# LSTM recurrence: split PSUM gate sums into per-product slots added by VectorE, merge the h_hi/h_lo operand, move cell state to its own PSUM bank, and re-home the gate-broadcast bank

A Trainium2 kernel in raw Bass, reviewed for correctness before it was run.

## The reference

~~~python
import numpy as np
import jax
import jax.numpy as jnp
def _softmax(x, axis=-1):
    return jax.nn.softmax(x, axis=axis)
def _gelu(x):
    return jax.nn.gelu(x, approximate=True)
def _silu(x):
    return jax.nn.silu(x)
def _sigmoid(x):
    return jax.nn.sigmoid(x)
def _layernorm(x, axis=-1, eps=1e-05):
    m = jnp.mean(x, axis=axis, keepdims=True)
    v = jnp.var(x, axis=axis, keepdims=True)
    return (x - m) / jnp.sqrt(v + eps)
def _scatter_add(tgt, idx, src, axis=0):
    return tgt.at[idx].add(src)
def _segment_sum(src, seg, n):
    return jax.ops.segment_sum(src, seg, n)
kernel_name = 'mk_cond_resid_d2_seqx_r4_da0455'
def setup_inputs(seed: int=0):
    np.random.seed(seed)
    _w = jnp.asarray
    def _rec_inputs():
        import jax
        import jax.numpy as jnp
        _rk = jax.random.key(seed)
        x = -0.000125 + 0.9999 * jax.random.normal(jax.random.fold_in(_rk, 1), (2, 1024, 256), jnp.float32)
        _lenS = 1024 - jax.random.randint(jax.random.fold_in(_rk, 7), (2,), 0, max(1, 1024 // 4) + 1, jnp.int32)
        _lenS2 = 1024 - jax.random.randint(jax.random.fold_in(_rk, 8), (2,), 0, max(1, 1024 // 4) + 1, jnp.int32)
        cond_1024 = -0.00493535 + 1.00056 * jax.random.normal(jax.random.fold_in(_rk, 11), (2, 256), jnp.float32)
        return (x, cond_1024)
    x, cond_1024 = _rec_inputs()
    def _L0_cond_setup():
        import jax, jax.numpy as jnp
        import numpy as np
        import math
        N, T, D, H = (64, 128, 256, 256)
        key = jax.random.key(seed)
        k1, k2, k3, k4 = jax.random.split(key, 4)
        x = jax.random.normal(k1, (N, T, D), dtype=jnp.float32)
        h0 = jax.random.normal(k2, (N, H), dtype=jnp.float32)
        Wx = jax.random.normal(k3, (D, 4 * H), dtype=jnp.float32) / math.sqrt(D)
        Wh = jax.random.normal(k4, (H, 4 * H), dtype=jnp.float32) / math.sqrt(H)
        b = jnp.zeros((4 * H,), dtype=jnp.float32)
        return {'x': x, 'h0': h0, 'Wx': Wx, 'Wh': Wh, 'b': b}
    _L0_cond_all = _L0_cond_setup()
    _L0_cond_in = {k: v for k, v in _L0_cond_all.items() if k in ('Wx', 'Wh', 'b')}
    del _L0_cond_all
    def _L1_cond_setup():
        import jax, jax.numpy as jnp
        import numpy as np
        D_MODEL = 256
        D_FF = 1024
        N_EXPERTS = 8
        TOP_K = 2
        N_SHARED = 2
        B, T = (4, 512)
        key = jax.random.key(seed)
        ks = jax.random.split(key, 9)
        Hs = D_FF // 2
        Hr = D_FF // 4
        inp = {'x': jax.random.normal(ks[0], (B, T, D_MODEL), dtype=jnp.float32), 't_emb': jax.random.normal(ks[1], (B, D_MODEL), dtype=jnp.float32), 'W_router': 0.01 * jax.random.normal(ks[2], (N_EXPERTS, 2 * D_MODEL), dtype=jnp.float32), 'router_bias': jnp.zeros((N_EXPERTS,), dtype=jnp.float32), 's_w1': 0.02 * jax.random.normal(ks[3], (N_SHARED, Hs, D_MODEL), dtype=jnp.float32), 's_w3': 0.02 * jax.random.normal(ks[4], (N_SHARED, Hs, D_MODEL), dtype=jnp.float32), 's_w2': 0.02 * jax.random.normal(ks[5], (N_SHARED, D_MODEL, Hs), dtype=jnp.float32), 'r_w1': 0.02 * jax.random.normal(ks[6], (N_EXPERTS, Hr, D_MODEL), dtype=jnp.float32), 'r_w2': 0.02 * jax.random.normal(ks[7], (N_EXPERTS, D_MODEL, Hr), dtype=jnp.float32)}
        return inp
    _L1_cond_all = _L1_cond_setup()
    _L1_cond_in = {k: v for k, v in _L1_cond_all.items() if k in ('W_router', 'router_bias', 's_w1', 's_w3', 's_w2', 'r_w1', 'r_w2')}
    del _L1_cond_all
    return {'x': x, 'cond_1024': cond_1024, 'L0_cond_Wx': _L0_cond_in['Wx'], 'L0_cond_Wh': _L0_cond_in['Wh'], 'L0_cond_b': _L0_cond_in['b'], 'L1_cond_W_router': _L1_cond_in['W_router'], 'L1_cond_router_bias': _L1_cond_in['router_bias'], 'L1_cond_s_w1': _L1_cond_in['s_w1'], 'L1_cond_s_w3': _L1_cond_in['s_w3'], 'L1_cond_s_w2': _L1_cond_in['s_w2'], 'L1_cond_r_w1': _L1_cond_in['r_w1'], 'L1_cond_r_w2': _L1_cond_in['r_w2']}
def reference(x, cond_1024, L0_cond_Wx, L0_cond_Wh, L0_cond_b, L1_cond_W_router, L1_cond_router_bias, L1_cond_s_w1, L1_cond_s_w3, L1_cond_s_w2, L1_cond_r_w1, L1_cond_r_w2):
    import jax
    import jax.numpy as jnp
    def _L0_cond_ref(x, h0, Wx, Wh, b):
        import jax, jax.numpy as jnp
        import numpy as np
        import math
        N, T, D, H = (64, 128, 256, 256)
        Hdim = h0.shape[1]
        c0 = jnp.zeros_like(h0)
        xW = jnp.einsum('ntd,dk->tnk', x, Wx) + b
        def step(carry, xw_t):
            prev_h, prev_c = carry
            a = xw_t + prev_h @ Wh
            i = jax.nn.sigmoid(a[:, :Hdim])
            f = jax.nn.sigmoid(a[:, Hdim:2 * Hdim])
            o = jax.nn.sigmoid(a[:, 2 * Hdim:3 * Hdim])
            g = jnp.tanh(a[:, 3 * Hdim:])
            next_c = f * prev_c + i * g
            next_h = o * jnp.tanh(next_c)
            return ((next_h, next_c), next_h)
        _, hs = jax.lax.scan(step, (h0, c0), xW)
        return jnp.transpose(hs, (1, 0, 2))
    def _L1_cond_ref(x, t_emb, W_router, router_bias, s_w1, s_w3, s_w2, r_w1, r_w2):
        import jax, jax.numpy as jnp
        import numpy as np
        D_MODEL = 256
        D_FF = 1024
        N_EXPERTS = 8
        TOP_K = 2
        N_SHARED = 2
        B, T = (4, 512)
        Bn, Tn, C = x.shape
        N = Bn * Tn
        x_flat = x.reshape(N, C)
        t_flat = jnp.broadcast_to(t_emb[:, None, :], (Bn, Tn, C)).reshape(N, C)
        shared_out = jnp.zeros_like(x_flat)
        for e in range(N_SHARED):
            h = jax.nn.silu(x_flat @ s_w1[e].T) * (x_flat @ s_w3[e].T)
            shared_out = shared_out + h @ s_w2[e].T
        shared_out = shared_out / N_SHARED
        router_in = jnp.concatenate([x_flat, t_flat], axis=-1)
        s = jax.nn.sigmoid((router_in @ W_router.T).astype(jnp.float32))
        sel_scores = s + router_bias
        _, topk_idx = jax.lax.top_k(sel_scores, TOP_K)
        s_sel = jnp.take_along_axis(s, topk_idx, axis=1)
        denom = jnp.sum(s_sel, axis=1, keepdims=True)
        gates = jnp.where(denom > 1e-09, s_sel / (denom + 1e-09), 1.0 / TOP_K).astype(x.dtype)
        gates_full = jnp.sum(jax.nn.one_hot(topk_idx, N_EXPERTS, dtype=x.dtype) * gates[..., None], axis=1)
        routed_out = jnp.zeros_like(x_flat)
        for e in range(N_EXPERTS):
            h = jax.nn.gelu(x_flat @ r_w1[e].T, approximate=False)
            routed_out = routed_out + h @ r_w2[e].T * gates_full[:, e:e + 1]
        out = (shared_out + routed_out) / (N_SHARED + TOP_K)
        return out.reshape(Bn, Tn, C)
    x = x + _L0_cond_ref(x, cond_1024, L0_cond_Wx, L0_cond_Wh, L0_cond_b)
    x = x + _L1_cond_ref(x, cond_1024, L1_cond_W_router, L1_cond_router_bias, L1_cond_s_w1, L1_cond_s_w3, L1_cond_s_w2, L1_cond_r_w1, L1_cond_r_w2)
    return x
_drawn_inputs = setup_inputs
def setup_inputs(seed=0):
    import zlib
    import numpy as np
    out = dict(_drawn_inputs(seed))
    spreads = {'L0_cond_b': (0.0, 0.1), 'L1_cond_router_bias': (0.0, 0.737)}
    factors = {'cond_1024': 8.0,
     'L1_cond_W_router': 8.0,
     'L1_cond_s_w1': 8.0,
     'L1_cond_s_w3': 8.0,
     'L1_cond_s_w2': 8.0,
     'L1_cond_r_w1': 5.933,
     'L1_cond_r_w2': 5.759}
    for name, (base, spread) in spreads.items():
        noise = np.random.default_rng([zlib.crc32(name.encode()), seed]).standard_normal(out[name].shape)
        drawn = base * np.exp(spread * noise) if base else spread * noise
        out[name] = jnp.asarray(drawn.astype(out[name].dtype))
    for name, factor in factors.items():
        out[name] = (out[name] * factor).astype(out[name].dtype)
    return out
~~~

## The kernel before

This version passed the check below.

~~~python
from contextlib import ExitStack
import numpy as np
import concourse.bass as bass
from concourse import mybir
ALU = mybir.AluOpType
ACT = mybir.ActivationFunctionType
F32 = mybir.dt.float32
F16 = mybir.dt.float16
U32 = mybir.dt.uint32
AX = mybir.AxisListType
RMAX = bass.bass_isa.ReduceOp.max
P = 128
B, T, D = 2, 1024, 256
KC = D // P
H4 = 4 * D
MC = H4 // P
HC = KC * B
GATES = MC * B
GI, FG, OG = 4 * B, 2 * B, 2 * B
NTOK = B * T
U = 8
BANK = 512
TILE = 512
NT = NTOK // TILE
SUB = TILE // P
NE = 8
FSH = 1024
NQ = FSH // P
HR = 256
S0 = 2.0 ** 20
OWN = 5
def cond_resid_kernel(nc, xT, condT, wx, wh, bT, wr, rb, sw1, sw3, sw2, rw1, rw2, eye, iota, outT):
    with ExitStack() as ctx:
        def sb(name, shape, dt=F32):
            return ctx.enter_context(nc.sbuf_tensor(name, shape, dt))
        def sem(name):
            return ctx.enter_context(nc.semaphore(name))
        gates = ctx.enter_context(nc.psum_tensor("gates", [P, 3 * BANK], F32))
        work = ctx.enter_context(nc.psum_tensor("work", [P, 5 * BANK], F32))
        gi_ps = gates[:, BANK - GI:BANK]
        f_ps = gates[:, BANK:BANK + FG]
        o_ps = gates[:, 2 * BANK:2 * BANK + OG]
        pairs = [gates[:, BANK:3 * BANK], work[:, 0:2 * BANK]]
        acc = work[:, 2 * BANK:4 * BANK]
        gb_ps = work[:, 4 * BANK:5 * BANK]
        x_sb = sb("x_sb", [P, KC, NTOK])
        cond_sb = sb("cond_sb", [P, HC])
        wx_sb = sb("wx_sb", [P, KC, H4])
        wh_sb = sb("wh_sb", [P, KC, H4])
        wh_hi = sb("wh_hi", [P, KC, H4], F16)
        wh_lo = sb("wh_lo", [P, KC, H4], F16)
        b_sb = sb("b_sb", [P, MC])
        xw = sb("xw", [P, (T + 1) * GATES])
        wr_sb = sb("wr_sb", [P, 2 * KC, NE])
        rb_sb = sb("rb_sb", [P, NE])
        sw1_sb = sb("sw1_sb", [P, KC, FSH])
        sw3_sb = sb("sw3_sb", [P, KC, FSH])
        sw2_sb = sb("sw2_sb", [P, NQ, D])
        rw1_sb = sb("rw1_sb", [P, KC, NE * HR])
        rw2_sb = sb("rw2_sb", [P, NE * HR // P, D])
        eye_sb = sb("eye_sb", [P, P])
        iota_sb = sb("iota_sb", [P, NE])
        wmax = sb("wmax", [P, 1])
        wtop = sb("wtop", [P, 1])
        sc = sb("sc", [P, 8])
        half_p, inv_p, w_scale = sc[:, 0:1], sc[:, 1:2], sc[:, 2:3]
        zero16 = sb("zero16", [P, P], F16)
        h_hi = sb("h_hi", [P, HC], F16)
        h_lo = sb("h_lo", [P, HC], F16)
        h32 = sb("h32", [P, U, HC])
        tgi = sb("tgi", [P, GI])
        tf = sb("tf", [P, FG, 2])
        to = sb("to", [P, OG])
        to1 = sb("to1", [P, OG])
        ig2 = sb("ig2", [P, HC])
        add = sb("add", [P, HC, 2])
        cs = sb("cs", [P, HC, 2])
        tc = sb("tc", [P, HC])
        cexp = sb("cexp", [P, KC, P])
        tpart = sb("tpart", [P, NE])
        xt = sb("xt", [P, KC, TILE])
        rt = sb("rt", [P, 10, SUB, NE])
        m8 = sb("m8", [P, SUB, 8])
        i8 = sb("i8", [P, SUB, 8], U32)
        if8 = sb("if8", [P, SUB, 8])
        den = sb("den", [P, 4, SUB])
        gfull = sb("gfull", [P, SUB, NE])
        th = sb("th", [P, 2, 2 * TILE])
        uu = sb("uu", [P, 2, TILE])
        hid = sb("hid", [P, 2, 2 * TILE])
        osb = sb("osb", [P, KC, TILE])
        s_x, s_lw, s_mw = sem("x_loaded"), sem("lstm_weights_loaded"), sem("moe_weights_loaded")
        s_own = sem("vector_step_done")
        s_setup = sem("vector_setup_done")
        s_top = sem("max_over_partitions")
        s_bits = sem("psum_bits_set")
        s_xwp, s_xwc = sem("xw_product"), sem("xw_copied")
        s_hhi, s_hlo = sem("h_hi_ready"), sem("h_lo_ready")
        s_gi, s_f, s_o = sem("gi_summed"), sem("f_summed"), sem("o_summed")
        s_tgi, s_tf, s_to, s_tc = sem("gi_tanh"), sem("f_tanh"), sem("o_tanh"), sem("c_tanh")
        s_c = sem("c_ready")
        s_seq = sem("lstm_done")
        s_xt = sem("tile_copied")
        s_lg, s_lc, s_lt = sem("logits"), sem("logits_clamped"), sem("logits_tanh")
        s_chain = sem("vector_router_done")
        s_gate = sem("gates_ready")
        s_up, s_act, s_hid, s_dn = sem("up_done"), sem("act_done"), sem("hidden_ready"), sem("down_done")
        s_gb, s_acc = sem("gate_broadcast"), sem("tile_summed")
        s_fin, s_st = sem("tile_finished"), sem("tile_stored")
        def take_back(eng, s, n):
            eng.wait_ge(s, n)
            eng.sem_inc(s, -n)
        block = ctx.enter_context(nc.Block())
        @block.sync
        def _(sp):
            for dst, src in ((x_sb, xT), (wx_sb, wx), (b_sb, bT)):
                sp.dma_start(dst[:], src).then_inc(s_x, 16)
            for dst, src in ((wh_sb, wh), (cond_sb, condT)):
                sp.dma_start(dst[:], src).then_inc(s_lw, 16)
            for dst, src in ((wr_sb, wr), (rb_sb, rb), (sw1_sb, sw1), (sw3_sb, sw3), (sw2_sb, sw2),
                             (rw1_sb, rw1), (rw2_sb, rw2), (eye_sb, eye), (iota_sb, iota)):
                sp.dma_start(dst[:], src).then_inc(s_mw, 16)
            with sp.Fori(0, NT) as n:
                sp.sem_inc(s_acc, 1)
                take_back(sp, s_fin, 1)
                sp.dma_start(outT[:, :, bass.ds(n * TILE, TILE)], osb[:]).then_inc(s_st, 16)
                sp.wait_ge(s_st, 16)
                sp.sem_inc(s_st, -16)
        @block.gpsimd
        def _(pool):
            pool.wait_ge(s_setup, 1)
            nc.gpsimd.partition_all_reduce(wtop[:], wmax[:], P, RMAX).then_inc(s_top, 1)
        def silu_or_gelu(k):
            return k < NQ
        @block.scalar
        def _(act):
            nc.scalar.preload_act_table(ACT.Gelu)
            with act.Fori(0, T // U):
                for u in range(U):
                    act.wait_ge(s_gi, u + 1)
                    nc.scalar.activation(tgi[:], gi_ps, ACT.Tanh, scale=0.5 / S0).then_inc(s_tgi, 1)
                    act.wait_ge(s_f, u + 1)
                    nc.scalar.activation(tf[:, :, 1], f_ps, ACT.Tanh, scale=0.5 / S0).then_inc(s_tf, 1)
                    act.wait_ge(s_o, u + 1)
                    nc.scalar.activation(to[:], o_ps, ACT.Tanh, scale=0.5 / S0).then_inc(s_to, 1)
                    act.wait_ge(s_c, u + 1)
                    nc.scalar.activation(tc[:], cs[:, :, 1], ACT.Tanh).then_inc(s_tc, 1)
                for s in (s_gi, s_f, s_o, s_c):
                    take_back(act, s, U)
            with act.Fori(0, NT):
                act.wait_ge(s_lc, 1)
                nc.scalar.activation(rt[:, 1, :, :], rt[:, 0, :, :], ACT.Tanh, scale=-1.0 / 64).then_inc(s_lt, 1)
                for k in range(2 * NQ):
                    act.wait_ge(s_up, k + 1)
                    if k < NQ:
                        nc.scalar.activation(th[:, k % 2, 0:TILE], pairs[k % 2][:, 0:TILE], ACT.Tanh, scale=0.5).then_inc(s_act, 1)
                    else:
                        nc.scalar.activation(th[:, k % 2, :], pairs[k % 2], ACT.Gelu).then_inc(s_act, 1)
                take_back(act, s_up, 2 * NQ)
                take_back(act, s_lc, 1)
        @block.vector
        def _(dve):
            v = nc.vector
            done = [0]
            def link(ins):
                done[0] += 1
                ins.then_inc(s_own, 1)
                dve.wait_ge(s_own, done[0])
            dve.wait_ge(s_lw, 32)
            v.tensor_reduce(wmax[:], wh_sb[:], AX.XY, ALU.max, apply_absolute_value=True).then_inc(s_setup, 1)
            v.memset(zero16[:], 0.0).then_inc(s_setup, 1)
            dve.wait_ge(s_top, 1)
            link(v.tensor_scalar(sc[:, 3:4], wtop[:], 2.0 ** -40, None, ALU.max))
            link(v.tensor_scalar(sc[:, 4:5].bitcast(U32), sc[:, 3:4].bitcast(U32), 0x7F800000, None, ALU.bitwise_and))
            link(v.reciprocal(sc[:, 5:6], sc[:, 4:5]))
            link(v.tensor_scalar(sc[:, 6:7], sc[:, 5:6], 2.0 ** 13, S0, ALU.mult, ALU.min))
            link(v.tensor_scalar(w_scale, sc[:, 6:7], S0 / 2.0 ** 15, None, ALU.max))
            link(v.tensor_scalar(inv_p, w_scale, 1.0 / S0, None, ALU.mult))
            link(v.reciprocal(sc[:, 7:8], inv_p))
            link(v.tensor_scalar(half_p, sc[:, 7:8], 0.5, None, ALU.mult))
            for lo, hi, more in ((0, D, 2.0), (D, H4, 1.0)):
                link(v.tensor_scalar(wh_hi[:, :, lo:hi], wh_sb[:, :, lo:hi], w_scale, more, ALU.mult, ALU.mult))
                link(v.tensor_scalar(xw[:, 0:KC * (hi - lo)].rearrange("p (k n) -> p k n", k=KC), wh_sb[:, :, lo:hi],
                                     w_scale, more, ALU.mult, ALU.mult))
                link(v.tensor_tensor(wh_lo[:, :, lo:hi], xw[:, 0:KC * (hi - lo)].rearrange("p (k n) -> p k n", k=KC),
                                     wh_hi[:, :, lo:hi], ALU.subtract))
            dve.wait_ge(s_x, 48)
            steps = TILE // B
            for n in range(NT):
                for m in range(MC):
                    k = n * MC + m
                    dst = xw[:, n * steps * GATES:(n + 1) * steps * GATES].rearrange("p (t g) -> p t g", g=GATES)
                    dve.wait_ge(s_xwp, k + 1)
                    ins = v.tensor_scalar(dst[:, :, m * B:(m + 1) * B],
                                          work[:, (k % 2) * BANK:(k % 2) * BANK + TILE].rearrange("p (t b) -> p t b", b=B),
                                          b_sb[:, m:m + 1], S0 * (2.0 if m < 2 else 1.0), ALU.add, ALU.mult)
                    ins.then_inc(s_xwc, 1)
            v.memset(xw[:, T * GATES:(T + 1) * GATES], 0.0).then_inc(s_xwc, 1)
            dve.wait_ge(s_xwp, NT * MC + 1)
            dve.wait_ge(s_xwc, NT * MC + 1)
            link(v.tensor_scalar(rt[:, 0, 0:2, :], work[:, 2 * BANK:2 * BANK + GATES], S0, None, ALU.mult))
            link(v.tensor_scalar(rt[:, 0, 0, 0:4], rt[:, 0, 0, 0:4], 2.0, None, ALU.mult))
            link(v.tensor_tensor(xw[:, 0:GATES], xw[:, 0:GATES], rt[:, 0, 0:2, :], ALU.add))
            dve.wait_ge(s_bits, 1)
            v.tensor_copy(gates[:, BANK - GI:BANK + FG], xw[:, 0:GI + FG])
            v.tensor_copy(o_ps, xw[:, GI + FG:GATES])
            link(v.memset(tf[:], 0.0))
            link(v.memset(add[:], 0.0))
            v.memset(h_hi[:], 0.0).then_inc(s_hhi, 1)
            v.memset(h_lo[:], 0.0).then_inc(s_hlo, 1)
            take_back(dve, s_own, done[0])
            with dve.Fori(0, T // U) as it:
                for u in range(U):
                    own = OWN * u
                    dve.wait_ge(s_tgi, u + 1)
                    v.scalar_tensor_tensor(ig2[:], tgi[:, HC:2 * HC], 1.0, tgi[:, 0:HC], ALU.add, ALU.mult).then_inc(s_own, 1)
                    dve.wait_ge(s_own, own + 1)
                    v.scalar_tensor_tensor(add[:, :, 1], ig2[:], 0.5, add[:, :, 0], ALU.mult, ALU.add).then_inc(s_own, 1)
                    dve.wait_ge(s_tf, u + 1)
                    dve.wait_ge(s_own, own + 2)
                    v.tensor_tensor_scan(cs[:].rearrange("p c two -> p (c two)"), tf[:].rearrange("p c two -> p (c two)"),
                                         add[:].rearrange("p c two -> p (c two)"), 0.0, ALU.mult, ALU.add).then_inc(s_c, 1)
                    dve.wait_ge(s_to, u + 1)
                    v.tensor_scalar(to1[:], to[:], 1.0, half_p, ALU.add, ALU.mult).then_inc(s_own, 1)
                    nxt = (it * U + u + 1) * GATES
                    v.tensor_copy(gates[:, BANK - GI:BANK + FG], xw[:, bass.ds(nxt, GI + FG)])
                    v.tensor_copy(o_ps, xw[:, bass.ds(nxt + GI + FG, OG)])
                    dve.wait_ge(s_tc, u + 1)
                    dve.wait_ge(s_own, own + 3)
                    v.tensor_tensor(h_hi[:], to1[:], tc[:], ALU.mult).then_inc(s_hhi, 1)
                    v.tensor_tensor(h32[:, u, :], to1[:], tc[:], ALU.mult).then_inc(s_own, 1)
                    dve.wait_ge(s_own, own + 4)
                    v.tensor_tensor(h_lo[:], h32[:, u, :], h_hi[:], ALU.subtract).then_inc(s_hlo, 1)
                    v.tensor_scalar(add[:, :, 0], cs[:, :, 1], 0.5, None, ALU.mult).then_inc(s_own, 1)
                for k in range(KC):
                    xs = x_sb[:, k, bass.ds(it * (U * B), U * B)].rearrange("p (u b) -> p u b", b=B)
                    v.scalar_tensor_tensor(xs, h32[:, :, k * B:(k + 1) * B], inv_p, xs, ALU.mult, ALU.add).then_inc(s_own, 1)
                for s in (s_tgi, s_tf, s_to, s_tc):
                    take_back(dve, s, U)
                take_back(dve, s_own, OWN * U + KC)
            dve.wait_ge(s_mw, 16 * 9)
            v.tensor_copy(cexp[:].rearrange("p k (t b) -> p k t b", b=B),
                          cond_sb[:].rearrange("p (k o b) -> p k o b", k=KC, o=1).broadcast_to([P, KC, P // B, B])).then_inc(s_seq, 1)
            dve.wait_ge(s_lg, 1)
            v.tensor_copy(tpart[:], gb_ps[:, 0:NE]).then_inc(s_chain, 1)
            take_back(dve, s_chain, 1)
            take_back(dve, s_lg, 1)
            with dve.Fori(0, NT) as n:
                ch = [0]
                def chain(ins):
                    ch[0] += 1
                    ins.then_inc(s_chain, 1)
                    dve.wait_ge(s_chain, ch[0])
                v.tensor_copy(xt[:], x_sb[:, :, bass.ds(n * TILE, TILE)]).then_inc(s_xt, 1)
                dve.wait_ge(s_lg, 1)
                lg, nl, e, num, dn, s, mask, t0, t1, t2 = (rt[:, j] for j in range(10))
                chain(v.tensor_tensor(t0, gb_ps[:, 0:SUB * NE].rearrange("p (s e) -> p s e", e=NE),
                                      tpart[:].rearrange("p (o e) -> p o e", o=1).broadcast_to([P, SUB, NE]), ALU.add))
                v.tensor_scalar(lg, t0, 80.0, -80.0, ALU.min, ALU.max).then_inc(s_lc, 1)
                dve.wait_ge(s_lt, 1)
                chain(v.tensor_scalar(num, nl, 1.0, None, ALU.add))
                chain(v.tensor_scalar(dn, nl, -1.0, 1.0, ALU.mult, ALU.add))
                chain(v.reciprocal(t0, dn))
                chain(v.tensor_tensor(e, num, t0, ALU.mult))
                for a, b in ((t0, e), (e, t0), (t0, e), (e, t0), (t0, e)):
                    chain(v.tensor_tensor(a, b, b, ALU.mult))
                chain(v.tensor_scalar(t1, t0, 1.0, None, ALU.add))
                chain(v.reciprocal(s, t1))
                chain(v.tensor_tensor(t0, s, rb_sb[:].rearrange("p (o e) -> p o e", o=1).broadcast_to([P, SUB, NE]), ALU.add))
                for j in range(SUB):
                    ins = v.max(m8[:, j, :], t0[:, j, :])
                    ins.then_inc(s_chain, 1)
                    ch[0] += 1
                dve.wait_ge(s_chain, ch[0])
                for j in range(SUB):
                    v.max_index(i8[:, j, :], m8[:, j, :], t0[:, j, :]).then_inc(s_chain, 1)
                    ch[0] += 1
                dve.wait_ge(s_chain, ch[0])
                chain(v.tensor_copy(if8[:], i8[:]))
                for j in range(SUB):
                    v.tensor_scalar(t1[:, j, :], iota_sb[:], if8[:, j, 0:1], None, ALU.is_equal).then_inc(s_chain, 1)
                    ch[0] += 1
                dve.wait_ge(s_chain, ch[0])
                for j in range(SUB):
                    v.scalar_tensor_tensor(mask[:, j, :], iota_sb[:], if8[:, j, 1:2], t1[:, j, :],
                                           ALU.is_equal, ALU.add).then_inc(s_chain, 1)
                    ch[0] += 1
                dve.wait_ge(s_chain, ch[0])
                chain(v.tensor_tensor(t0, s, mask, ALU.mult))
                chain(v.tensor_reduce(den[:, 0, :], t0, AX.X, ALU.add))
                chain(v.tensor_scalar(den[:, 1, :], den[:, 0, :], 1e-9, None, ALU.add))
                chain(v.reciprocal(den[:, 2, :], den[:, 1, :]))
                chain(v.tensor_scalar(den[:, 3, :], den[:, 0, :], 1e-9, None, ALU.is_gt))
                chain(v.tensor_tensor(den[:, 2, :], den[:, 2, :], den[:, 3, :], ALU.mult))
                chain(v.tensor_scalar(den[:, 1, :], den[:, 0, :], 1e-9, 0.5, ALU.is_le, ALU.mult))
                for j in range(SUB):
                    v.tensor_scalar(t1[:, j, :], mask[:, j, :], den[:, 1, j:j + 1], None, ALU.mult).then_inc(s_chain, 1)
                    ch[0] += 1
                dve.wait_ge(s_chain, ch[0])
                for j in range(SUB):
                    v.scalar_tensor_tensor(gfull[:, j, :], t0[:, j, :], den[:, 2, j:j + 1], t1[:, j, :],
                                           ALU.mult, ALU.add).then_inc(s_chain, 1)
                    ch[0] += 1
                dve.wait_ge(s_chain, ch[0])
                v.tensor_copy(gfull[:], gfull[:]).then_inc(s_gate, 1)
                for k in range(2 * NQ):
                    dve.wait_ge(s_act, k + 1)
                    if k >= 2:
                        dve.wait_ge(s_dn, k - 1)
                    if k < NQ:
                        chain(v.scalar_tensor_tensor(uu[:, k % 2, :], th[:, k % 2, 0:TILE], 1.0, pairs[k % 2][:, 0:TILE],
                                                     ALU.add, ALU.mult))
                        v.scalar_tensor_tensor(hid[:, k % 2, 0:TILE], uu[:, k % 2, :], 1.0 / 16, pairs[k % 2][:, TILE:2 * TILE],
                                               ALU.mult, ALU.mult).then_inc(s_hid, 1)
                    else:
                        dve.wait_ge(s_gb, k - NQ + 1)
                        gbc = gb_ps.rearrange("p (o t) -> p o t", o=1).broadcast_to([P, 2, TILE])
                        v.scalar_tensor_tensor(hid[:, k % 2, :].rearrange("p (o t) -> p o t", o=2),
                                               th[:, k % 2, :].rearrange("p (o t) -> p o t", o=2), 0.25, gbc,
                                               ALU.mult, ALU.mult).then_inc(s_hid, 1)
                dve.wait_ge(s_dn, 2 * NQ)
                take_back(dve, s_acc, 1)
                v.tensor_tensor(osb[:], acc.rearrange("p (k t) -> p k t", k=KC),
                                x_sb[:, :, bass.ds(n * TILE, TILE)], ALU.add).then_inc(s_fin, 1)
                take_back(dve, s_chain, ch[0])
                take_back(dve, s_lg, 1)
                take_back(dve, s_act, 2 * NQ)
                take_back(dve, s_dn, 2 * NQ)
                take_back(dve, s_gb, NE)
                take_back(dve, s_lt, 1)
        @block.tensor
        def _(pe):
            mm = nc.tensor.matmul
            pe.wait_ge(s_setup, 2)
            for ps, n in ((gi_ps, GI), (f_ps, FG), (o_ps, OG)):
                last = mm(ps, zero16[:], zero16[:, 0:n], start=True, stop=True, skip_group_check=True)
            last.then_inc(s_bits, 1)
            pe.wait_ge(s_x, 48)
            for n in range(NT):
                for m in range(MC):
                    k = n * MC + m
                    if k >= 2:
                        pe.wait_ge(s_xwc, k - 1)
                    for c in range(KC):
                        last = mm(work[:, (k % 2) * BANK:(k % 2) * BANK + TILE], wx_sb[:, c, m * P:(m + 1) * P],
                                  x_sb[:, c, n * TILE:(n + 1) * TILE], start=(c == 0), stop=(c == KC - 1))
                    last.then_inc(s_xwp, 1)
            pe.wait_ge(s_lw, 32)
            for m in range(MC):
                for c in range(KC):
                    last = mm(work[:, 2 * BANK + m * B:2 * BANK + (m + 1) * B], wh_sb[:, c, m * P:(m + 1) * P],
                              cond_sb[:, c * B:(c + 1) * B], start=(c == 0), stop=(c == KC - 1))
            last.then_inc(s_xwp, 1)
            def gate(ps, m0, n, halves):
                for j in range(n):
                    m = m0 + j
                    for c in range(KC):
                        for w, h in halves:
                            last = mm(ps[:, j * B:(j + 1) * B], w[:, c, m * P:(m + 1) * P], h[:, c * B:(c + 1) * B],
                                      start=False, stop=True, skip_group_check=True)
                return last
            with pe.Fori(0, T // U):
                for u in range(U):
                    pe.wait_ge(s_hhi, u + 1)
                    gate(gi_ps, 0, 4, ((wh_lo, h_hi), (wh_hi, h_hi)))
                    pe.wait_ge(s_hlo, u + 1)
                    gate(gi_ps, 0, 4, ((wh_hi, h_lo),)).then_inc(s_gi, 1)
                    gate(f_ps, 4, 2, ((wh_lo, h_hi), (wh_hi, h_hi), (wh_hi, h_lo))).then_inc(s_f, 1)
                    gate(o_ps, 6, 2, ((wh_lo, h_hi), (wh_hi, h_hi), (wh_hi, h_lo))).then_inc(s_o, 1)
                take_back(pe, s_hhi, U)
                take_back(pe, s_hlo, U)
            pe.wait_ge(s_seq, 1)
            pe.wait_ge(s_mw, 16 * 9)
            for c in range(KC):
                last = mm(gb_ps[:, 0:NE], cexp[:, c, :], wr_sb[:, KC + c, :], start=(c == 0), stop=(c == KC - 1))
            last.then_inc(s_lg, 1)
            def up(k):
                if k >= 2:
                    pe.wait_ge(s_hid, k - 1)
                for half in range(2):
                    w, at = ((sw1_sb if half == 0 else sw3_sb), k * P) if k < NQ else (rw1_sb, (k - NQ) * HR + half * P)
                    for c in range(KC):
                        last = mm(pairs[k % 2][:, half * TILE:(half + 1) * TILE], w[:, c, at:at + P], xt[:, c, :],
                                  start=(c == 0), stop=(c == KC - 1))
                last.then_inc(s_up, 1)
            def spread(e):
                pe.wait_ge(s_hid, NQ + e)
                for j in range(SUB):
                    last = mm(gb_ps[:, j * P:(j + 1) * P], gfull[:, j, e:e + 1].broadcast_to([P, P]), eye_sb[:],
                              start=True, stop=True)
                last.then_inc(s_gb, 1)
            def down(k):
                pe.wait_ge(s_hid, k + 1)
                halves = 1 if k < NQ else 2
                for half in range(halves):
                    w = sw2_sb[:, k, :] if k < NQ else rw2_sb[:, (k - NQ) * 2 + half, :]
                    for c in range(KC):
                        last = mm(acc[:, c * TILE:(c + 1) * TILE], w[:, c * P:(c + 1) * P],
                                  hid[:, k % 2, half * TILE:(half + 1) * TILE], start=(k == 0), stop=(k == 2 * NQ - 1 and half == 1),
                                  skip_group_check=True)
                last.then_inc(s_dn, 1)
            with pe.Fori(0, NT):
                pe.wait_ge(s_xt, 1)
                for j in range(SUB):
                    for c in range(KC):
                        last = mm(gb_ps[:, j * NE:(j + 1) * NE], xt[:, c, j * P:(j + 1) * P], wr_sb[:, c, :],
                                  start=(c == 0), stop=(c == KC - 1))
                last.then_inc(s_lg, 1)
                up(0)
                for k in range(1, 2 * NQ):
                    up(k)
                    if k == NQ:
                        pe.wait_ge(s_gate, 1)
                    if k >= NQ:
                        spread(k - NQ)
                    down(k - 1)
                down(2 * NQ - 1)
                take_back(pe, s_xt, 1)
                take_back(pe, s_hid, 2 * NQ)
                take_back(pe, s_gate, 1)
def kernel(x, cond_1024, L0_cond_Wx, L0_cond_Wh, L0_cond_b, L1_cond_W_router, L1_cond_router_bias,
           L1_cond_s_w1, L1_cond_s_w3, L1_cond_s_w2, L1_cond_r_w1, L1_cond_r_w2):
    import concourse.bacc as bacc
    from concourse.bass_utils import run_bass_kernel_spmd
    def rows(a):
        a = np.asarray(a)
        return np.ascontiguousarray(a.reshape(a.shape[0] // P, P, -1).transpose(1, 0, 2))
    def gate_order(a):
        a = np.asarray(a)
        return np.concatenate([a[..., 3 * D:], a[..., :3 * D]], axis=-1)
    s_w1, s_w3, s_w2, r_w1, r_w2 = (np.asarray(a) for a in (L1_cond_s_w1, L1_cond_s_w3, L1_cond_s_w2, L1_cond_r_w1, L1_cond_r_w2))
    arrays = {
        "xT": rows(np.asarray(x).transpose(2, 1, 0).reshape(D, NTOK)),
        "condT": rows(np.asarray(cond_1024).T).reshape(P, HC),
        "wx": rows(gate_order(L0_cond_Wx)),
        "wh": rows(gate_order(L0_cond_Wh)),
        "bT": np.ascontiguousarray(gate_order(L0_cond_b).reshape(MC, P).T),
        "wr": rows(np.asarray(L1_cond_W_router).T),
        "rb": np.ascontiguousarray(np.broadcast_to(np.asarray(L1_cond_router_bias), (P, NE))),
        "sw1": rows(s_w1.reshape(FSH, D).T),
        "sw3": rows(s_w3.reshape(FSH, D).T),
        "sw2": rows(s_w2.transpose(0, 2, 1).reshape(FSH, D)),
        "rw1": rows(r_w1.reshape(NE * HR, D).T),
        "rw2": rows(r_w2.transpose(0, 2, 1).reshape(NE * HR, D)),
        "eye": np.eye(P, dtype=np.float32),
        "iota": np.ascontiguousarray(np.broadcast_to(np.arange(NE, dtype=np.float32), (P, NE))),
    }
    nc = bacc.Bacc("TRN2", target_bir_lowering=False, num_devices=1)
    args = [nc.dram_tensor(n, a.shape, mybir.dt.from_np(a.dtype), kind="ExternalInput").ap() for n, a in arrays.items()]
    args.append(nc.dram_tensor("outT", (P, KC, NTOK), F32, kind="ExternalOutput").ap())
    cond_resid_kernel(nc, *args)
    r = run_bass_kernel_spmd(nc, [arrays], core_ids=[0])
    got = r.results[0]["outT"]
    return np.ascontiguousarray(got.transpose(1, 0, 2).reshape(D, T, B).transpose(2, 1, 0))
~~~

## The change

The change shortens the recurrent step. `h_hi` and `h_lo` become one tile `hh`, so each `wh_hi` weight block is used once with four moving columns, and every gate column gets three PSUM slots: `wh_hi·h_hi`, the cross terms, and the input projection. VectorE adds the slots with `tensor_reduce`, so PE no longer accumulates onto engine-seeded data and the bit-setting matmuls go away. The cell update becomes one three-element scan per cell holding 2c, with its small operands in a separate PSUM bank `state`, and `gb_ps` moves into bank 0 of `gates` to make room.

~~~diff
--- before.py
+++ after.py
@@ -16,8 +16,9 @@
 MC = H4 // P
 HC = KC * B
 GATES = MC * B
 GI, FG, OG = 4 * B, 2 * B, 2 * B
+PARTS = 3
 NTOK = B * T
 U = 8
 BANK = 512
 TILE = 512
@@ -27,23 +28,30 @@
 FSH = 1024
 NQ = FSH // P
 HR = 256
 S0 = 2.0 ** 20
-OWN = 5
+OWN = 4
 def cond_resid_kernel(nc, xT, condT, wx, wh, bT, wr, rb, sw1, sw3, sw2, rw1, rw2, eye, iota, outT):
     with ExitStack() as ctx:
         def sb(name, shape, dt=F32):
             return ctx.enter_context(nc.sbuf_tensor(name, shape, dt))
         def sem(name):
             return ctx.enter_context(nc.semaphore(name))
         gates = ctx.enter_context(nc.psum_tensor("gates", [P, 3 * BANK], F32))
-        work = ctx.enter_context(nc.psum_tensor("work", [P, 5 * BANK], F32))
-        gi_ps = gates[:, BANK - GI:BANK]
-        f_ps = gates[:, BANK:BANK + FG]
-        o_ps = gates[:, 2 * BANK:2 * BANK + OG]
+        work = ctx.enter_context(nc.psum_tensor("work", [P, 4 * BANK], F32))
+        state = ctx.enter_context(nc.psum_tensor("state", [P, BANK], F32))
+        gi_ps = gates[:, BANK - PARTS * GI:BANK]
+        f_ps = gates[:, BANK:BANK + PARTS * FG]
+        o_ps = gates[:, 2 * BANK:2 * BANK + PARTS * OG]
+        gif_xw = gates[:, BANK - PARTS * GI:BANK + PARTS * FG].rearrange("p (m j b) -> p m j b", j=PARTS, b=B)[:, :, 2, :]
+        o_xw = o_ps.rearrange("p (m j b) -> p m j b", j=PARTS, b=B)[:, :, 2, :]
         pairs = [gates[:, BANK:3 * BANK], work[:, 0:2 * BANK]]
         acc = work[:, 2 * BANK:4 * BANK]
-        gb_ps = work[:, 4 * BANK:5 * BANK]
+        gb_ps = gates[:, 0:BANK]
+        f_sum = state[:, 0:FG]
+        tf = state[:, 32:32 + HC * 3].rearrange("p (c j) -> p c j", j=3)
+        cs = state[:, 64:64 + HC * 3].rearrange("p (c j) -> p c j", j=3)
+        tc = state[:, 96:96 + HC]
         x_sb = sb("x_sb", [P, KC, NTOK])
         cond_sb = sb("cond_sb", [P, HC])
         wx_sb = sb("wx_sb", [P, KC, H4])
         wh_sb = sb("wh_sb", [P, KC, H4])
@@ -63,20 +71,16 @@
         wmax = sb("wmax", [P, 1])
         wtop = sb("wtop", [P, 1])
         sc = sb("sc", [P, 8])
         half_p, inv_p, w_scale = sc[:, 0:1], sc[:, 1:2], sc[:, 2:3]
-        zero16 = sb("zero16", [P, P], F16)
-        h_hi = sb("h_hi", [P, HC], F16)
-        h_lo = sb("h_lo", [P, HC], F16)
+        hh = sb("hh", [P, KC, 2, B], F16)
         h32 = sb("h32", [P, U, HC])
         tgi = sb("tgi", [P, GI])
-        tf = sb("tf", [P, FG, 2])
         to = sb("to", [P, OG])
         to1 = sb("to1", [P, OG])
-        ig2 = sb("ig2", [P, HC])
-        add = sb("add", [P, HC, 2])
-        cs = sb("cs", [P, HC, 2])
-        tc = sb("tc", [P, HC])
+        gi_sum = sb("gi_sum", [P, GI])
+        o_sum = sb("o_sum", [P, OG])
+        add = sb("add", [P, HC, 3])
         cexp = sb("cexp", [P, KC, P])
         tpart = sb("tpart", [P, NE])
         xt = sb("xt", [P, KC, TILE])
         rt = sb("rt", [P, 10, SUB, NE])
@@ -92,12 +96,12 @@
         s_x, s_lw, s_mw = sem("x_loaded"), sem("lstm_weights_loaded"), sem("moe_weights_loaded")
         s_own = sem("vector_step_done")
         s_setup = sem("vector_setup_done")
         s_top = sem("max_over_partitions")
-        s_bits = sem("psum_bits_set")
         s_xwp, s_xwc = sem("xw_product"), sem("xw_copied")
         s_hhi, s_hlo = sem("h_hi_ready"), sem("h_lo_ready")
-        s_gi, s_f, s_o = sem("gi_summed"), sem("f_summed"), sem("o_summed")
+        s_gi, s_f, s_o = sem("gi_multiplied"), sem("f_multiplied"), sem("o_multiplied")
+        s_gis, s_fs, s_os = sem("gi_summed"), sem("f_summed"), sem("o_summed")
         s_tgi, s_tf, s_to, s_tc = sem("gi_tanh"), sem("f_tanh"), sem("o_tanh"), sem("c_tanh")
         s_c = sem("c_ready")
         s_seq = sem("lstm_done")
         s_xt = sem("tile_copied")
@@ -136,17 +140,17 @@
         def _(act):
             nc.scalar.preload_act_table(ACT.Gelu)
             with act.Fori(0, T // U):
                 for u in range(U):
-                    act.wait_ge(s_gi, u + 1)
-                    nc.scalar.activation(tgi[:], gi_ps, ACT.Tanh, scale=0.5 / S0).then_inc(s_tgi, 1)
-                    act.wait_ge(s_f, u + 1)
-                    nc.scalar.activation(tf[:, :, 1], f_ps, ACT.Tanh, scale=0.5 / S0).then_inc(s_tf, 1)
-                    act.wait_ge(s_o, u + 1)
-                    nc.scalar.activation(to[:], o_ps, ACT.Tanh, scale=0.5 / S0).then_inc(s_to, 1)
+                    act.wait_ge(s_gis, u + 1)
+                    nc.scalar.activation(tgi[:], gi_sum[:], ACT.Tanh, scale=0.5 / S0).then_inc(s_tgi, 1)
+                    act.wait_ge(s_fs, u + 1)
+                    nc.scalar.activation(tf[:, :, 1], f_sum, ACT.Tanh, scale=0.5 / S0).then_inc(s_tf, 1)
+                    act.wait_ge(s_os, u + 1)
+                    nc.scalar.activation(to[:], o_sum[:], ACT.Tanh, scale=0.5 / S0).then_inc(s_to, 1)
                     act.wait_ge(s_c, u + 1)
-                    nc.scalar.activation(tc[:], cs[:, :, 1], ACT.Tanh).then_inc(s_tc, 1)
-                for s in (s_gi, s_f, s_o, s_c):
+                    nc.scalar.activation(tc, cs[:, :, 2], ACT.Tanh, scale=0.5).then_inc(s_tc, 1)
+                for s in (s_gis, s_fs, s_os, s_c):
                     take_back(act, s, U)
             with act.Fori(0, NT):
                 act.wait_ge(s_lc, 1)
                 nc.scalar.activation(rt[:, 1, :, :], rt[:, 0, :, :], ACT.Tanh, scale=-1.0 / 64).then_inc(s_lt, 1)
@@ -167,9 +171,8 @@
                 ins.then_inc(s_own, 1)
                 dve.wait_ge(s_own, done[0])
             dve.wait_ge(s_lw, 32)
             v.tensor_reduce(wmax[:], wh_sb[:], AX.XY, ALU.max, apply_absolute_value=True).then_inc(s_setup, 1)
-            v.memset(zero16[:], 0.0).then_inc(s_setup, 1)
             dve.wait_ge(s_top, 1)
             link(v.tensor_scalar(sc[:, 3:4], wtop[:], 2.0 ** -40, None, ALU.max))
             link(v.tensor_scalar(sc[:, 4:5].bitcast(U32), sc[:, 3:4].bitcast(U32), 0x7F800000, None, ALU.bitwise_and))
             link(v.reciprocal(sc[:, 5:6], sc[:, 4:5]))
@@ -200,43 +203,51 @@
             dve.wait_ge(s_xwc, NT * MC + 1)
             link(v.tensor_scalar(rt[:, 0, 0:2, :], work[:, 2 * BANK:2 * BANK + GATES], S0, None, ALU.mult))
             link(v.tensor_scalar(rt[:, 0, 0, 0:4], rt[:, 0, 0, 0:4], 2.0, None, ALU.mult))
             link(v.tensor_tensor(xw[:, 0:GATES], xw[:, 0:GATES], rt[:, 0, 0:2, :], ALU.add))
-            dve.wait_ge(s_bits, 1)
-            v.tensor_copy(gates[:, BANK - GI:BANK + FG], xw[:, 0:GI + FG])
-            v.tensor_copy(o_ps, xw[:, GI + FG:GATES])
-            link(v.memset(tf[:], 0.0))
+            v.tensor_copy(gif_xw, xw[:, 0:GI + FG].rearrange("p (m b) -> p m b", b=B))
+            v.tensor_copy(o_xw, xw[:, GI + FG:GATES].rearrange("p (m b) -> p m b", b=B))
+            link(v.memset(state[:], 0.0))
+            link(v.memset(tf[:, :, 2], 1.0))
             link(v.memset(add[:], 0.0))
-            v.memset(h_hi[:], 0.0).then_inc(s_hhi, 1)
-            v.memset(h_lo[:], 0.0).then_inc(s_hlo, 1)
+            v.memset(hh[:], 0.0).then_inc(s_hhi, 1)
+            v.memset(rt[:, 0, :, :], 0.0).then_inc(s_hlo, 1)
             take_back(dve, s_own, done[0])
             with dve.Fori(0, T // U) as it:
                 for u in range(U):
                     own = OWN * u
+                    def parts(ps):
+                        return ps.rearrange("p (m j b) -> p m b j", j=PARTS, b=B)
+                    dve.wait_ge(s_gi, u + 1)
+                    v.tensor_reduce(gi_sum[:].rearrange("p (m b) -> p m b", b=B), parts(gi_ps), AX.X, ALU.add).then_inc(s_gis, 1)
                     dve.wait_ge(s_tgi, u + 1)
-                    v.scalar_tensor_tensor(ig2[:], tgi[:, HC:2 * HC], 1.0, tgi[:, 0:HC], ALU.add, ALU.mult).then_inc(s_own, 1)
+                    v.scalar_tensor_tensor(add[:, :, 2], tgi[:, HC:2 * HC], 1.0, tgi[:, 0:HC], ALU.add, ALU.mult).then_inc(s_own, 1)
+                    dve.wait_ge(s_f, u + 1)
+                    v.tensor_reduce(f_sum.rearrange("p (m b) -> p m b", b=B), parts(f_ps), AX.X, ALU.add).then_inc(s_fs, 1)
                     dve.wait_ge(s_own, own + 1)
-                    v.scalar_tensor_tensor(add[:, :, 1], ig2[:], 0.5, add[:, :, 0], ALU.mult, ALU.add).then_inc(s_own, 1)
                     dve.wait_ge(s_tf, u + 1)
-                    dve.wait_ge(s_own, own + 2)
-                    v.tensor_tensor_scan(cs[:].rearrange("p c two -> p (c two)"), tf[:].rearrange("p c two -> p (c two)"),
-                                         add[:].rearrange("p c two -> p (c two)"), 0.0, ALU.mult, ALU.add).then_inc(s_c, 1)
+                    v.tensor_tensor_scan(cs.rearrange("p c j -> p (c j)"), tf.rearrange("p c j -> p (c j)"),
+                                         add[:].rearrange("p c j -> p (c j)"), 0.0, ALU.mult, ALU.add).then_inc(s_c, 1)
+                    dve.wait_ge(s_o, u + 1)
+                    v.tensor_reduce(o_sum[:].rearrange("p (m b) -> p m b", b=B), parts(o_ps), AX.X, ALU.add).then_inc(s_os, 1)
+                    nxt = (it * U + u + 1) * GATES
+                    v.tensor_copy(gif_xw, xw[:, bass.ds(nxt, GI + FG)].rearrange("p (m b) -> p m b", b=B))
                     dve.wait_ge(s_to, u + 1)
                     v.tensor_scalar(to1[:], to[:], 1.0, half_p, ALU.add, ALU.mult).then_inc(s_own, 1)
-                    nxt = (it * U + u + 1) * GATES
-                    v.tensor_copy(gates[:, BANK - GI:BANK + FG], xw[:, bass.ds(nxt, GI + FG)])
-                    v.tensor_copy(o_ps, xw[:, bass.ds(nxt + GI + FG, OG)])
+                    v.tensor_copy(o_xw, xw[:, bass.ds(nxt + GI + FG, OG)].rearrange("p (m b) -> p m b", b=B))
+                    dve.wait_ge(s_own, own + 2)
                     dve.wait_ge(s_tc, u + 1)
+                    ht = to1[:].rearrange("p (k b) -> p k b", b=B), tc.rearrange("p (k b) -> p k b", b=B)
+                    v.tensor_tensor(hh[:, :, 0, :], *ht, ALU.mult).then_inc(s_hhi, 1)
+                    v.tensor_tensor(h32[:, u, :], to1[:], tc, ALU.mult).then_inc(s_own, 1)
                     dve.wait_ge(s_own, own + 3)
-                    v.tensor_tensor(h_hi[:], to1[:], tc[:], ALU.mult).then_inc(s_hhi, 1)
-                    v.tensor_tensor(h32[:, u, :], to1[:], tc[:], ALU.mult).then_inc(s_own, 1)
-                    dve.wait_ge(s_own, own + 4)
-                    v.tensor_tensor(h_lo[:], h32[:, u, :], h_hi[:], ALU.subtract).then_inc(s_hlo, 1)
-                    v.tensor_scalar(add[:, :, 0], cs[:, :, 1], 0.5, None, ALU.mult).then_inc(s_own, 1)
+                    v.tensor_tensor(hh[:, :, 1, :], h32[:, u, :].rearrange("p (k b) -> p k b", b=B), hh[:, :, 0, :],
+                                    ALU.subtract).then_inc(s_hlo, 1)
+                    v.tensor_scalar(add[:, :, 0:2], cs[:, :, 2:3].broadcast_to([P, HC, 2]), 0.5, None, ALU.mult).then_inc(s_own, 1)
                 for k in range(KC):
                     xs = x_sb[:, k, bass.ds(it * (U * B), U * B)].rearrange("p (u b) -> p u b", b=B)
                     v.scalar_tensor_tensor(xs, h32[:, :, k * B:(k + 1) * B], inv_p, xs, ALU.mult, ALU.add).then_inc(s_own, 1)
-                for s in (s_tgi, s_tf, s_to, s_tc):
+                for s in (s_gi, s_f, s_o, s_tgi, s_tf, s_to, s_tc):
                     take_back(dve, s, U)
                 take_back(dve, s_own, OWN * U + KC)
             dve.wait_ge(s_mw, 16 * 9)
             v.tensor_copy(cexp[:].rearrange("p k (t b) -> p k t b", b=B),
@@ -330,12 +341,8 @@
                 take_back(dve, s_lt, 1)
         @block.tensor
         def _(pe):
             mm = nc.tensor.matmul
-            pe.wait_ge(s_setup, 2)
-            for ps, n in ((gi_ps, GI), (f_ps, FG), (o_ps, OG)):
-                last = mm(ps, zero16[:], zero16[:, 0:n], start=True, stop=True, skip_group_check=True)
-            last.then_inc(s_bits, 1)
             pe.wait_ge(s_x, 48)
             for n in range(NT):
                 for m in range(MC):
                     k = n * MC + m
@@ -350,24 +357,31 @@
                 for c in range(KC):
                     last = mm(work[:, 2 * BANK + m * B:2 * BANK + (m + 1) * B], wh_sb[:, c, m * P:(m + 1) * P],
                               cond_sb[:, c * B:(c + 1) * B], start=(c == 0), stop=(c == KC - 1))
             last.then_inc(s_xwp, 1)
-            def gate(ps, m0, n, halves):
+            def low(ps, m0, n):
                 for j in range(n):
-                    m = m0 + j
-                    for c in range(KC):
-                        for w, h in halves:
-                            last = mm(ps[:, j * B:(j + 1) * B], w[:, c, m * P:(m + 1) * P], h[:, c * B:(c + 1) * B],
-                                      start=False, stop=True, skip_group_check=True)
+                    for c in range(KC):
+                        at = (j * PARTS + 1) * B
+                        mm(ps[:, at:at + B], wh_lo[:, c, (m0 + j) * P:(m0 + j + 1) * P], hh[:, c, 0, :],
+                           start=(j == 0 and c == 0), stop=False, skip_group_check=True)
+            def high(ps, m0, n):
+                for j in range(n):
+                    for c in range(KC):
+                        at = j * PARTS * B
+                        last = mm(ps[:, at:at + 2 * B], wh_hi[:, c, (m0 + j) * P:(m0 + j + 1) * P], hh[:, c, :, :],
+                                  start=False, stop=True, skip_group_check=True)
                 return last
             with pe.Fori(0, T // U):
                 for u in range(U):
                     pe.wait_ge(s_hhi, u + 1)
-                    gate(gi_ps, 0, 4, ((wh_lo, h_hi), (wh_hi, h_hi)))
+                    low(gi_ps, 0, 4)
+                    low(f_ps, 4, 2)
                     pe.wait_ge(s_hlo, u + 1)
-                    gate(gi_ps, 0, 4, ((wh_hi, h_lo),)).then_inc(s_gi, 1)
-                    gate(f_ps, 4, 2, ((wh_lo, h_hi), (wh_hi, h_hi), (wh_hi, h_lo))).then_inc(s_f, 1)
-                    gate(o_ps, 6, 2, ((wh_lo, h_hi), (wh_hi, h_hi), (wh_hi, h_lo))).then_inc(s_o, 1)
+                    high(gi_ps, 0, 4).then_inc(s_gi, 1)
+                    high(f_ps, 4, 2).then_inc(s_f, 1)
+                    low(o_ps, 6, 2)
+                    high(o_ps, 6, 2).then_inc(s_o, 1)
                 take_back(pe, s_hhi, U)
                 take_back(pe, s_hlo, U)
             pe.wait_ge(s_seq, 1)
             pe.wait_ge(s_mw, 16 * 9)
~~~

## The check

The check is the build for the chip, then a run in the instruction-level simulator with its race detector on. The run must end, and the outputs must be finite and agree with the reference within bounds. The ways it can end:

A. it passes
B. a data race: two accesses to the same memory (SBUF, PSUM or DRAM) that nothing orders, a PSUM bank conflict among them
C. a semaphore race: a wait that different increments can meet, or an increment or clear that is not ordered with a wait and can change what the wait sees
D. deadlock or hang: instructions wait on each other for ever, whether the build finds the cycle, the simulator stops, or the run times out
E. NaN or inf turns up in an output or on the way
F. wrong values: finite, but they differ from the reference by more than the check allows
G. a read of memory that was never written or still holds another tile's data, or an access out of bounds
H. the build refuses the kernel: no space, an operand or instruction that the hardware rules do not allow, or a check of the builder such as low-precision accumulation
I. the chip stops the program with an error

## The review, before the run

**Written bits and slots.** `low` sets `start=(j == 0 and c == 0)`, once per bank per step. By the Trainium skill's page "PSUM — Partial Sum Buffer", that clears the bits of the whole 2 KiB bank and leaves the data. `gi_ps` is columns 488–511 (bank 0), `f_ps` 512–523 (bank 1) and `o_ps` 1024–1035 (bank 2), so no clear reaches another gate's open sum. In `low`, slot 1 of each later j finds clear bits and overwrites, then c=1 adds. In `high`, slot 0 overwrites at c=0 while slot 1 adds, and c=1 adds to both. Slot 2 is never a matmul output, so the projection survives the clear. VectorE already reads the router matmuls' columns, whose bits a later `start` in the same bank cleared, so such a read is accepted.

**Banks 0–2, PE against VectorE.**
- The gi reduce waits for `s_gi` while PE is at most in bank 1 or 2. The f reduce waits for `s_f` while PE is in bank 2.
- `gif_xw` and `o_xw` are refilled after `dve.wait_ge(s_o, u + 1)`, when PE has no matmul left in the step.
- PE resumes on `s_hhi`, raised by a later VectorE instruction. The earlier version relied on the same in-order completion for its copies.
- The refills also follow `s_tgi`, `s_tf` and `s_to`, so each reduce has finished reading.

**Bank 7, `state`.** Only VectorE and ScalarE touch it, and they alternate:
- The f reduce writes `f_sum`; ScalarE reads it and writes `tf`; the scan waits for `s_tf`.
- ScalarE's `tc` activation runs after `s_c`. Until `s_tc`, VectorE does the o reduce, the two copies and `to1`, none of them in bank 7.
- The next ScalarE access needs `s_fs`, which follows the `add` update.
- No VectorE instruction has two PSUM tensor inputs: the scan takes `tf` and SBUF `add`; the products take `to1` and `tc`.

**Same-engine order.** `s_own` rises four times per step (`add[:, :, 2]`, `to1`, `h32`, `add[:, :, 0:2]`), which matches `OWN = 4`. Waits at +1, +2 and +3 cover the scan, the products and the subtraction. The loop returns 4·8+2 = 34. The scan to `add` update dependency is ordered through `s_c`, ScalarE and `s_tc`.

**Other semaphores.** PE raises `s_gi`, `s_f` and `s_o` eight times per trip and VectorE returns eight. VectorE raises `s_gis`, `s_fs`, `s_os` and `s_c` eight times and ScalarE returns eight. `s_hhi` and `s_hlo` keep their lead of one; the `rt` memset supplies the first `s_hlo`. `s_setup` now reaches 1, and its only waiter asks for 1. The wait order has no cycle.

**Arithmetic.** With `tf` = [0, tanh(f/2), 1] and `add` = [c, c, (1+tanh(i/2))·tanh(g)], the scan gives c, 2σ(f)c, then 2c′. `tc` uses `scale=0.5` and the update halves again. Every `tf` slot is initialised by `memset(state[:], 0.0)` and `memset(tf[:, :, 2], 1.0)`. The sum order changes only at fp32 rounding level.

**Space and reuse.** PSUM is 3+4+1 = 8 banks. `gb_ps` in bank 0 is disjoint from `pairs[0]` (banks 1–2), and its first matmul waits for `s_seq`, after the recurrence.

**Shapes.** The reduce inputs are [P, m, b, j] with three free dimensions. The moving operand `hh[:, c, :, :]` is [P, 2, 2] against a [P, 4] output. Element-wise calls already mix such shapes (`rt[:, 0, 0:2, :]` with 16 flat columns), but no earlier matmul did.

**Least trust: `hh`.** After `s_hhi`, PE's `low` reads `hh[:, c, 0, :]` while VectorE writes `hh[:, :, 1, :]`, and nothing orders the two. In fp16 elements PE reads 0–1 and 4–5; VectorE writes 2–3 and 6–7. The bytes are disjoint, but elements 4–5 lie inside the span of the strided write. A byte-exact detector accepts this; one that compares spans would not. `high`, which reads all of `hh`, waits for `s_hlo`. The next overwrite of `hh` follows `s_o`.

Chances: A 0.80, B 0.06, C 0.01, D 0.02, E 0.01, F 0.04, G 0.01, H 0.04, I 0.01

Forecast: A

## The result

The version passed the check.

## An earlier try

An earlier version of this change failed with a data race:

~~~text
RaceCondition: Single-core race (core 0)
WRITE(gates) without proper synchronization with prior op READ(gates) which is DVE instruction #63, but this WRITE is only synchronized with DVE instructions through #61.
Prior Instruction I-348 : DVE TensorReduce wait:S[o_multiplied]>=1 out=[dt.float32@o_sum_set:[[4, 128], [1, 4]]] in=[dt.float32@gates_set+1024:[[1536, 128], [6, 2], [1, 2], [2, 3]]] op=AluOpType.add axis=AxisListType.X  update:S[o_summed]++1
Current Instruction I-360 : DVE TensorCopy out=[dt.float32@gates_set+1028:[[1536, 128], [6, 2], [1, 2]]] in=[dt.float32@xw_set:R[DVE_tmp_365][[16400, 128], [1, 4]]] 
~~~

From that version to this one:

~~~diff
--- before.py
+++ after.py
@@ -231,9 +231,9 @@
                     v.tensor_reduce(o_sum[:].rearrange("p (m b) -> p m b", b=B), parts(o_ps), AX.X, ALU.add).then_inc(s_os, 1)
                     nxt = (it * U + u + 1) * GATES
                     v.tensor_copy(gif_xw, xw[:, bass.ds(nxt, GI + FG)].rearrange("p (m b) -> p m b", b=B))
-                    v.tensor_copy(o_xw, xw[:, bass.ds(nxt + GI + FG, OG)].rearrange("p (m b) -> p m b", b=B))
                     dve.wait_ge(s_to, u + 1)
                     v.tensor_scalar(to1[:], to[:], 1.0, half_p, ALU.add, ALU.mult).then_inc(s_own, 1)
+                    v.tensor_copy(o_xw, xw[:, bass.ds(nxt + GI + FG, OG)].rearrange("p (m b) -> p m b", b=B))
                     dve.wait_ge(s_own, own + 2)
                     dve.wait_ge(s_tc, u + 1)
                     ht = to1[:].rearrange("p (k b) -> p k b", b=B), tc.rearrange("p (k b) -> p k b", b=B)
~~~

## Why

**The refill of `o_xw` decides the case.** The o reduce reads all three slots of `o_ps`, and `v.tensor_copy(o_xw, ...)` overwrites slot 2 of the same columns. Both run on VectorE, and program order alone does not count as order for the detector. In the earlier try the copy stood before `dve.wait_ge(s_to, u + 1)`, and the race detector reported a WRITE of `gates` against the READ by "DVE instruction #63", synchronized only "through #61".

The numbers can be counted. Up to the loop VectorE issues 1 reduce, 8 scale steps, 6 weight splits, 32 projection copies, 1 memset, 3 links, 2 copies and 5 memsets, which is 58. At u = 0 of the first trip the gi reduce is then #59, the `add[:, :, 2]` product #60, the f reduce #61, the scan #62 and the o reduce #63. The wait on `s_tf` proves the f reduce finished, through `s_fs` and ScalarE, and nothing later.

In the present version the copy stands after the wait on `s_to`. The chain is o reduce, `s_os`, ScalarE's tanh of `o_sum`, `s_to`, copy. Moving this one line is the whole difference between the race and the pass.

**The refill of `gif_xw` may stay before that wait.** It overwrites only slots read by the gi and f reduces, #59 and #61, and the waits on `s_tgi` and `s_tf` cover both. The copy also follows the wait on `s_o`, so PE has finished with banks 0 and 1 for the step.

**PE's next step.** It starts on `s_hhi`, raised by a VectorE instruction behind both refills. The message's "through #61" suggests that the detector takes a signal as covering the engine's earlier instructions, and the pass agrees.

**Written bits.** `start=(j == 0 and c == 0)` clears a bank once per gate and step. With `start=(c == 0)`, each later j would clear the bits of the earlier cross terms, and `high` would overwrite `wh_lo·h_hi` there (not run). During the recurrence slot 2 is written only by VectorE, so the clear, which leaves data alone, does not harm it.

**Counts.** `s_own` rises 4 per step, so a trip gives 4·8 + 2 = 34, and `OWN * U + KC` takes back 34. Had `OWN` stayed 5, VectorE at u = 1 would wait for 6 after only 5 increments and stop (not run). The wait at `own + 1` of the next step also covers the previous `add[:, :, 0:2]` update, so the next scan may overwrite `cs`.

**Shared tiles.** `low` reads `hh[:, c, 0, :]` while VectorE may write `hh[:, :, 1, :]`. The bytes are disjoint but interleaved, and the pass shows that the detector accepts this. `high` waits for `s_hlo`. In `state`, ScalarE and VectorE take turns through `s_fs`, `s_tf`, `s_c` and `s_tc`.

**Values.** The scan gives c, then 2σ(f)c, then 2c′; `scale=0.5` and the 0.5 in the update undo the doubling.

The evidence does not settle how much margin the outputs have, nor which of the other waits are strictly needed, since no run left one out.

## On a chip

The order of the `o_xw` refill before PE's next write to bank 2 rests on VectorE instructions completing in order ahead of the `s_hhi` and `s_hlo` signals, which the code assumes and the simulator accepts, but no chip run is shown. The Trainium skill's page "PSUM — Partial Sum Buffer" says that two engines in one bank and quadrant at once end in a collision error, so the turn-taking in `state` and `gates` is one thing that a chip run would test.

## The review in hindsight

The forecast was right, and the deciding step was the ordering of the refills behind the reduces through ScalarE's signals. That step was stated too loosely: "The refills also follow `s_tgi`, `s_tf` and `s_to`, so each reduce has finished reading." `gif_xw` stands before the wait on `s_to`; it is ordered behind its readers because it touches only columns read by the gi and f reduces, which `s_tgi` and `s_tf` cover. Of the two refills, only `o_xw` needs `s_to`, and it has it.

Treating the two copies as one hid how narrow the safety is, since one line of movement separates this version from the race. The review put least trust in the interleaved halves of `hh`, which the detector accepted, and not in the position of `o_xw`. Its point that `s_own` gives 34 per trip holds, as does its reading of the single clear per bank.

## What to carry to other kernels

When a reader moves from one engine to another, recheck every later overwrite of what it reads: here the gate sums went from ScalarE to VectorE, and a VectorE overwrite then needed proof that a VectorE read had finished. Match each overwrite with every reader of what it overwrites and find the wait that covers each reader, copy by copy. A semaphore that returns through another engine can give that proof, but only for writes placed after the wait.
